# A change to a kernel

A Trainium2 kernel in raw Bass. Each change is traced through the code before it is run; then its result is given, and at the end why.

## The inputs

From the reference program:

~~~python
kernel_name = 'mk_cond_resid_d4_seqx_r4_f61d52'
~~~

The reference program's inputs, by name, type and shape:

~~~text
x: float32 [8, 256, 512]
cond_2048: float32 [8, 512]
L0_cond_Wq: float32 [256, 256]
L0_cond_Wk: float32 [256, 256]
L0_cond_Wv: float32 [256, 256]
L0_cond_b: float32 [1]
L1_cond_W_emb: float32 [512, 1024]
L1_cond_b_emb: float32 [1024]
L1_cond_g_norm: float32 [512]
L1_cond_W_qkv: float32 [512, 1536]
L1_cond_g_q: float32 [32]
L1_cond_g_k: float32 [32]
L1_cond_W_out: float32 [512, 512]
L2_cond_W_ih: float32 [512, 1536]
L2_cond_W_hh: float32 [512, 1536]
L2_cond_b_ih: float32 [1536]
L2_cond_b_hh: float32 [1536]
L3_cond_rms_weight: float32 [512]
L3_cond_Wk: float32 [512, 512]
L3_cond_Wo: float32 [512, 512]
L3_cond_ln_gamma: float32 [512]
L3_cond_ln_beta: float32 [512]
~~~

## The kernel

This version passes the check below. Parts that the changes do not touch are left out, as marked.

~~~python
from contextlib import ExitStack
import numpy as np
import concourse.bass as bass
from concourse import mybir
F32 = mybir.dt.float32
F16 = mybir.dt.float16
ALU = mybir.AluOpType
ACT = mybir.ActivationFunctionType
AX = mybir.AxisListType
P = 128
B, N, D = 8, 256, 512
H = 16
DH0 = N // H
DH1 = D // H
NC, DC = N // P, D // P
G = H // 4
MC = 3 * DC
NB = 8
TB = N // NB
EPS = 1e-6
QS = 32.0
LOGIT0 = 1.0 / (QS * QS * DH0 ** 0.5)
LOGIT1 = 1.0 / (QS * QS * DH1 ** 0.5)
ROW = 4096.0
MASKED = 60000.0
HS = 2.0 ** 11
WS = 2.0 ** 10
GS = HS * WS
IS = 2.0 ** 6
def build(nc, x, cond, Wq0, Wk0, Wv0, b0, W_emb, b_emb, g_norm, W_qkv, g_q, g_k, W_out,
          W_ih, W_hh, b_ih, b_hh, rms_w, Wk3, Wo3, gamma, beta, out):
    top = ExitStack()
    with top:
        def sem(name):
            return top.enter_context(nc.semaphore(name))
        def sb(ctx, name, shape, dt=F32):
            return ctx.enter_context(nc.sbuf_tensor(name, shape, dt))
        def scratch(name, shape, dt):
            return nc.dram_tensor(name, shape, dt, kind="Internal").ap()
# ... lines 40 to 42 left out
        pA, pB, pC, pD = [top.enter_context(nc.psum_tensor(f"bank_pair_{n}", [P, 2, 512], F32)) for n in "ABCD"]
        xT = sb(top, "xT", [P, DC, B, N])
# ... lines 45 to 60 left out
def as_f32(rep):
    return rep[:, :, :, :].rearrange("p n h d -> p (n h d)").bitcast(F32)
def key_weights(rep):
    start = DC * 3 * D
    return as_f32(rep)[:, start:start + DC * D].rearrange("p (c n) -> p c n", c=DC)
def attention(nc, sem, sb, x, cond, Wq0, Wk0, Wv0, b0, W_emb, b_emb, g_norm, W_qkv, g_q, g_k, W_out,
              mask_rows, parts0, parts1, pA, pB, pC, pD, xT, ident, condT, rep, W_ih, w_ih):
    w_in, w_ih_ld, w_ih_hi, w_ih_lo = w_ih
    with ExitStack() as ctx:
        def t(name, shape, dt=F32):
            return sb(ctx, name, shape, dt)
# ... lines 72 to 114 left out
        tick = t("tick", [P, 1])
# ... lines 116 to 130 left out
        with ExitStack() as prep:
# ... lines 132 to 136 left out
            def _(sp):
                for n, w in enumerate((Wq0, Wk0, Wv0)):
                    sp.dma_start(w0[n], w.rearrange("(c p) n -> p c n", p=P)).then_inc(c_w0, 16)
                sp.dma_start(cond_sb, cond).then_inc(c_cond, 16)
                sp.dma_start(xs[:, :, :], x[bass.ds(0, 1), :, :].rearrange("o (c p) d -> p (o c) d", p=P)).then_inc(ld_x, 16)
                we = W_emb.rearrange("(c p) n -> p c n", p=P)
                for n in range(2):
                    sp.dma_start(wemb[n], we[:, 2 * n:2 * n + 2, :]).then_inc(c_emb, 16)
                sp.wait_ge(c_rows, 2)
                sp.dma_start(mask_rows, rows[:, :, :]).then_inc(c_rows_out, 16)
            @block.scalar
            def _(act):
                nc.scalar.preload_act_table_set("natural_log_exp_and_others")
            @block.gpsimd
            def _(pool):
                pool.wait_ge(c_zero, 2)
                pool.affine_select(out=ident[:, :], in_=ident[:, :], compare_op=ALU.not_equal, fill=1.0,
                                   base=0, pattern=[[-1, P]], channel_multiplier=1).then_inc(c_diag, 1)
                pool.affine_select(out=low_sel[:, :], in_=low_sel[:, :], compare_op=ALU.not_equal, fill=1.0,
                                   base=-66, pattern=[[0, 1]], channel_multiplier=1).then_inc(c_diag, 1)
                for row in (65, 66):
                    pool.dma_start(bcol[row:row + 1, :], b0.rearrange("(a n) -> a n", a=1)).then_inc(c_bias, 16)
                pool.wait_ge(c_diag, 2)
                nc.gpsimd.memset(k_rep[:, :, :].bitcast(F32), 0.0).then_inc(c_fill, 1)
            @block.vector
            def _(dve):
# ... lines 163 to 177 left out
                for n in range(3):
                    src = (pA, pA, pB)[n][:, n % 2, :].rearrange("p (c o) -> p c o", c=NC)
                    nc.vector.tensor_copy(W0T[:, n, :, :], src).then_inc(c_copied, 1)
                dve.wait_ge(c_condt, 1)
                nc.vector.tensor_copy(condT[:, :, :], pC[:, 0, 0:DC * B].rearrange("p (c b) -> p c b", c=DC)).then_inc(c_copied, 1)
# ... lines 183 to 253 left out
        BESIDE = list(beside())
# ... lines 255 to 259 left out
        def _(sp):
            def load_x(b, first=False):
                if not first:
                    sp.wait_ge(v_ps, b)
                    sp.dma_start(xs[:, :, :], x[bass.ds(b, 1), :, :].rearrange("o (c p) d -> p (o c) d", p=P)).then_inc(ld_x, 16)
                    sp.wait_ge(kf_ok, b)
                sp.dma_start(mask_bc[:, :], cond[bass.ds(b, 1), :].broadcast_to([P, D])).then_inc(ld_mask, 16)
            def load_x1(b, first=False):
                if not first:
                    sp.wait_ge(res_ps, b)
                sp.dma_start(x1[:, :, :], x[bass.ds(b, 1), :, :].rearrange("o (c p) d -> p (o c) d", p=P)).then_inc(ld_x1, 16)
            def spread(b, first=False):
                if not first:
                    sp.wait_ge(st_ps, b * U0)
                sp.dma_start(k_rep[64:67, :, :], mask_rows[bass.ds(b, 1), :, :].rearrange("o r t -> (o r) t").unsqueeze(1)
                             .broadcast_to([3, H, D])).then_inc(ld_rows, 16)
                for i, (rep0, rows) in enumerate(((q_rep, ((0, 0), (0, 32), (1, 16), (1, 48))), (k_rep, ((2, 0), (2, 16), (3, 32), (3, 48))))):
                    for n, ready in ((0, q_hi_ok), (1, q_lo_ok)) if i == 0 else ((2, k_hi_ok), (3, k_lo_ok)):
                        sp.wait_ge(ready, b + 1)
                        sp.dma_start(parts0[n].rearrange("(c h) d t -> (h d) c t", c=2), part[n][:, :, :]).then_inc(st_parts, 16)
                    sp.wait_ge(st_parts, b * 64 + (i + 1) * 32)
                    for n, row in rows:
                        sp.dma_start(rep0[row:row + DH0, :, :], parts0[n].rearrange("h d t -> d h t")).then_inc(ld_rep, 16)
            def place_max(b):
                sp.wait_ge(max_ok, b + 1)
                sp.dma_start(q_rep[96:97, :, :].rearrange("o h (c t) -> o (h c) t", c=DC), max_row[:, :]).then_inc(ld_max, 16)
            def move_y(b):
                for g in range(G):
                    sp.wait_ge(y_ok, b * G + g + 1)
                    for j in range(4):
                        r = (4 * g + j) * DH0
                        sp.dma_start(y[r % P:r % P + DH0, r // P, :], y_pad[g % 2][32 * j:32 * j + DH0, :]).then_inc(ld_y[g % 2], 16)
            def spread1(e):
                Q, K = ((0, 0), (0, 64), (1, 32), (1, 96)), ((2, 0), (2, 32), (3, 64), (3, 96))
# ... lines 294 to 341 left out
            def project_v(half):
                for tc in range(2 * half, 2 * half + 2):
                    for c in range(NC):
                        last = nc.tensor.matmul(pC[:, tc // 2, (tc % 2) * N:(tc % 2) * N + N], xs[:, c, tc * P:tc * P + P],
                                                W0T[:, 2, c, :], start=(tc % 2 == 0 and c == 0), stop=(c == NC - 1),
                                                skip_group_check=True)
                if half == 1:
                    last.then_inc(v_ps, 1)
# ... lines 350 to 363 left out
            def max_to_row(b):
                pe.wait_ge(neg_max, b + 1)
                nc.tensor.matmul(pA[0:H * DC, 0, 0:P], head_max[:, :], ident[:, :], start=True, stop=True).then_inc(max_ps, 1)
# ... lines 367 to 372 left out
                def unit(u):
                    return u // 2 // DC, u // 2 % DC, slice(u % 2 * N, u % 2 * N + N)
                def weigh(u):
                    g, kc, queries = unit(u)
                    pe.wait_ge(exp_ok, b * U0 + (u + 1))
                    if u % (2 * DC) == 0 and g >= 2:
                        pe.wait_ge(y_ok, b * G + (g - 1))
                    for j in range(4):
                        last = nc.tensor.matmul(pC[32 * j:32 * j + 32, g % 2, queries], v_aug[:, kc, 4 * g + j, :],
                                                probs[u // 2 % 2][:, j, queries],
                                                start=(u % (2 * DC) == 0), stop=(kc == DC - 1), skip_group_check=True)
                    last.then_inc(pv_ps, 1)
# ... lines 385 to 426 left out
            def v_tokens(e, n):
                tc, c = n // DC, n % DC
                if n == 0:
                    pe.wait_ge(hln_ok, e * M8 + M8)
                if c == 0 and tc == 1:
                    pe.wait_ge(qn_ok, e * M8 + M8)
                last = nc.tensor.matmul(pD[:, tc, :], xnT[:, c, tc * P:tc * P + P], wqkv[:, c, 2 * D:3 * D],
                                        start=(c == 0), stop=(c == DC - 1))
                if n == NC * DC - 1:
                    last.then_inc(v1_ps, 1)
# ... lines 437 to 452 left out
            def max1_to_row(e):
                pe.wait_ge(neg_max1, e + 1)
                nc.tensor.matmul(pC[0:H * NC, 0, 0:P], head_max1[:, :], ident[:, :], start=True, stop=True).then_inc(max1_ps, 1)
# ... lines 456 to 481 left out
            def residual(e, oc):
                if oc == 0:
                    pe.wait_ge(oT_ok, e * G + G)
                o = pD[:, oc // 2, (oc % 2) * N:(oc % 2) * N + N]
                for tc in range(NC):
                    nc.tensor.matmul(o[:, tc * P:tc * P + P], x1[:, tc, oc * P:oc * P + P], ident[:, :],
                                     start=(oc % 2 == 0 and tc == 0), stop=False, skip_group_check=True)
                for c in range(DC):
                    last = nc.tensor.matmul(o, wout[:, c, oc * P:oc * P + P], oT[:, c, :], start=False, stop=(c == DC - 1),
                                            skip_group_check=True)
                if oc == DC - 1:
                    last.then_inc(res_ps, 1)
# ... lines 494 to 511 left out
            def film_chunk(m):
                for k in range(DC):
                    last = nc.tensor.matmul(pD[:, 0, m * B:m * B + B], wemb[k // 2][:, k % 2, m * P:m * P + P], condT[:, k, :],
                                            start=(m == 0 and k == 0), stop=(k == DC - 1), skip_group_check=True)
                last.then_inc(c_film, 1)
# ... lines 517 to 536 left out
        def _(act):
            def q_parts(b):
                act.wait_ge(q_ps, b + 1)
                nc.scalar.activation(q_hi[:, :, :], pA[:, :, :], ACT.Copy, scale=QS).then_inc(q_hi_ok, 1)
            def kv_parts(b):
                act.wait_ge(kf_ok, b + 1)
                nc.scalar.activation(k_hi[:, :, :], kf[:, :, :], ACT.Copy).then_inc(k_hi_ok, 1)
                act.wait_ge(v_ps, b + 1)
                nc.scalar.activation(v_aug[:, :, :, 0:DH0], pC[:, :, :].rearrange("p a (b h d) -> p (a b) h d", b=2, d=DH0),
                                     ACT.Copy).then_inc(v_ok, 1)
            def max_rows(b):
                act.wait_ge(max_ps, b + 1)
                nc.scalar.activation(max_row[:, :], pA[0:H * DC, 0, 0:P], ACT.Copy).then_inc(max_ok, 1)
            def attend(b):
                for u in range(U0):
                    act.wait_ge(st_ps, b * U0 + (u + 1))
                    if u >= 4:
                        act.wait_ge(pv_ps, b * U0 + (u - 3))
                    nc.scalar.activation(probs[u // 2 % 2][:, :, u % 2 * N:u % 2 * N + N],
                                         pair[u % 2][:, :, :].rearrange("p a (b t) -> p (a b) t", b=2), ACT.Exp, scale=LOGIT0).then_inc(exp_ok, 1)
                act.wait_ge(sums_ok, b * G + G)
                nc.scalar.activation(sums[:, :], sums[:, :], ACT.Ln).then_inc(log0_ok, 1)
                act.wait_ge(log0_ok, b + 1)
                nc.scalar.activation(sums[:, :], sums[:, :], ACT.Exp, scale=-1.0).then_inc(inv_ok, 1)
            def token_rms(e):
                for c in range(NC):
                    if c < NC - 1:
                        act.wait_ge(x1_ok, e * (NC - 1) + (c + 1))
                    else:
                        act.wait_ge(x1_last, e + 1)
                    nc.scalar.activation(xn[:, c, :], x1[:, c, :], ACT.Square, accum_out=sq_sum[:, c:c + 1]).then_inc(ss_ok, 1)
                act.wait_ge(ss_ok, e * 2 + 2)
                nc.scalar.activation(rstd[:, :], sq_sum[:, :], ACT.Ln, bias=eps_d[:, 0:1]).then_inc(sse_ok, 1)
                act.wait_ge(sse_ok, e + 1)
                nc.scalar.activation(rstd[:, :], rstd[:, :], ACT.Exp, scale=-0.5).then_inc(rstd_ok, 1)
            def qk_chunk(e, m):
                def head_rms(m):
                    act.wait_ge(hss_ps, e * M8 + (m + 1))
                    if m >= 2:
                        act.wait_ge(qn_ok, e * M8 + (m - 1))
                    nc.scalar.activation(head_rstd[m % 2][:, :], pD[:, 0, 0:N], ACT.Ln, bias=eps_h[:, 0:1]).then_inc(hln_ok, 1)
                    act.wait_ge(hln_ok, e * M8 + (m + 1))
                    nc.scalar.activation(head_rstd[m % 2][:, :], head_rstd[m % 2][:, :], ACT.Exp, scale=-0.5).then_inc(hrs_ok, 1)
                def hi_part(m):
                    if m == 0 and not isinstance(e, int):
                        act.wait_ge(st_parts, e * 64 + 128)
                    act.wait_ge(qn_ok, e * M8 + (m + 1))
                    nc.scalar.activation(hi1[:, m // DC, m % DC, :], qn[m % 2][:, :], ACT.Copy).then_inc(hi_ok, 1)
                if m < M8:
                    act.wait_ge(qk_ps, e * M8 + (m + 1))
# ... lines 587 to 595 left out
            def inverse1(e, g):
                act.wait_ge(pv1_ps, e * G + (g + 1))
                if g >= 1:
                    act.wait_ge(oT_ok, e * G + g)
                nc.scalar.activation(inv_sum[:, :], pD[:, g % 2, N:2 * N], ACT.Ln).then_inc(log1_ok, 1)
                act.wait_ge(log1_ok, e * G + (g + 1))
                nc.scalar.activation(inv_sum[:, :], inv_sum[:, :], ACT.Exp, scale=-1.0).then_inc(inv1_ok, 1)
            def steps(order, e, b):
                for kind, n in order:
# ... lines 605 to 608 left out
                    elif kind == "v" and n == NC * DC - 1:
                        act.wait_ge(v1_ps, e + 1)
                        nc.scalar.activation(v1[:, :, :], pD[:, :, :], ACT.Copy).then_inc(v1_ok, 1)
                    elif kind == "row1":
                        act.wait_ge(max1_ps, e + 1)
                        nc.scalar.activation(max1_row[:, :], pC[0:H * NC, 0, 0:P], ACT.Copy).then_inc(max1_ok, 1)
                    elif kind == "score1":
                        act.wait_ge(st1_ps, e * H + (n + 1))
# ... lines 617 to 637 left out
            for k in range(DC):
                nc.scalar.activation(w_in[:, 0, k, :], w_ih_f32[:, k, :], ACT.Copy, scale=WS).then_inc(w_ih_hi, 1)
            steps(ALONE1[ROW1:], B - 1, None)
        @block.vector
        def _(dve):
            def q_parts(b, first=False):
                dve.wait_ge(q_hi_ok, b + 1)
                nc.vector.scalar_tensor_tensor(out=q_lo[:, :, :], in0=pA[:, :, :], scalar=QS, in1=q_hi[:, :, :],
                                               op0=ALU.mult, op1=ALU.subtract).then_inc(q_lo_ok, 1)
                if not first:
                    add_last(b - 1)
                dve.wait_ge(ld_mask, b * 16 + 16)
                dve.wait_ge(k_ps, b + 1)
                for c in range(NC):
                    last = nc.vector.scalar_tensor_tensor(out=kf[:, c, :], in0=pB[:, c, :], scalar=QS, in1=mask_bc[:, :],
                                                          op0=ALU.mult, op1=ALU.mult)
                last.then_inc(kf_ok, 1)
            def k_part(b):
                dve.wait_ge(kf_ok, b + 1)
                dve.wait_ge(k_hi_ok, b + 1)
                nc.vector.tensor_tensor(k_lo[:, :, :], kf[:, :, :], k_hi[:, :, :], ALU.subtract).then_inc(k_lo_ok, 1)
            def attend(b):
                for g in range(G):
                    dve.wait_ge(pv_ps, b * U0 + 2 * DC * (g + 1))
                    if g >= 1:
                        dve.wait_ge(y_ok, b * G + g)
                    nc.vector.memset(tick[:, :], 0.0).then_inc(ticked, 1)
                    nc.vector.stream_shuffle(sums[:, :], pC[:, g % 2, :], [16 + n % 16 for n in range(32)]).then_inc(sums_ok, 1)
                    if g < G - 1:
# ... lines 667 to 672 left out
            def add_last(e):
                for n in range(2):
                    dve.wait_ge(ld_y[n], e * 128 + 128)
                dve.wait_ge(ld_x1, e * 16 + 16)
                nc.vector.tensor_tensor(x1[:, NC - 1, :], x1[:, NC - 1, :], y[:, NC - 1, :], ALU.add).then_inc(x1_last, 1)
            def normalise(e):
                dve.wait_ge(rstd_ok, e + 1)
                for c in range(NC):
                    nc.vector.tensor_scalar(xn[:, c, :], x1[:, c, :], rstd[:, c:c + 1], D ** 0.5, ALU.mult, ALU.mult).then_inc(xn_ok, 1)
            def tokens(e):
                dve.wait_ge(xnT_ps, e + 1)
                for c in range(DC):
                    nc.vector.tensor_scalar(xnT[:, c, :], pD[:, c // 2, (c % 2) * N:(c % 2) * N + N],
                                            film_scale[:, c, bass.ds(e, 1)], film_shift[:, c, bass.ds(e, 1)],
                                            ALU.mult, ALU.add).then_inc(xnT_ok, 1)
            def qk_chunk(e, m):
                def lo_part(m):
                    dve.wait_ge(hi_ok, e * M8 + (m + 1))
                    nc.vector.tensor_tensor(lo1[:, m // DC, m % DC, :], qn[m % 2][:, :], hi1[:, m // DC, m % DC, :],
                                            ALU.subtract).then_inc(lo_ok, 1)
                dve.wait_ge(hrs_ok, e * M8 + (m + 1))
                if m >= 2:
# ... lines 695 to 722 left out
            def residual(e):
                dve.wait_ge(res_ps, e + 1)
                dve.wait_ge(oT_ok, e * G + G)
                nc.vector.tensor_tensor(xT[:, :, bass.ds(e, 1), :].rearrange("p c o t -> p c (o t)"),
                                        pD[:, :, :].rearrange("p a (b t) -> p (a b) t", b=2), oT[:, :, :], ALU.add).then_inc(xT_ok, 1)
# ... lines 728 to 731 left out
            dve.wait_ge(c_b, 2)
            nc.vector.tensor_tensor(brow[64:67, :], bcol[64:67, :], brow[64:67, :], ALU.subtract).then_inc(c_b, 1)
            dve.wait_ge(c_b, 3)
            nc.vector.tensor_scalar(q_rep[64:67, :, :], q_rep[64:67, :, :], brow[64:67, 0:1], None, ALU.add).then_inc(c_b, 1)
# ... lines 736 to 763 left out
            for k in range(DC):
                dve.wait_ge(w_ih_hi, k + 1)
                nc.vector.scalar_tensor_tensor(out=w_in[:, 1, k, :], in0=w_ih_f32[:, k, :], scalar=WS, in1=w_in[:, 0, k, :],
                                               op0=ALU.mult, op1=ALU.subtract).then_inc(w_ih_lo, 1)
            steps(ALONE1[ROW1 + 1:], B - 1, None)
            residual(B - 1)
        @block.gpsimd
        def _(pool):
            pair_of_rows = float(np.array([ROW, ROW], np.float16).view(np.float32)[0])
            nc.gpsimd.memset(v_aug[:, :, :, DH0:], 1.0).then_inc(c_later, 1)
            for tile, v in ((bemb_c, b_emb), (gn_c, g_norm)):
                pool.dma_start(tile[:, :], v.rearrange("(c p) -> p c", p=P), allow_slow_non_contiguous=True).then_inc(c_vec, 16)
            pool.wait_ge(c_later, 1)
            nc.gpsimd.memset(k_rep[96:97, :, :].bitcast(F32), pair_of_rows).then_inc(c_later, 1)
            pool.wait_ge(c_later, 2)
            nc.gpsimd.memset(max1_rows[:, :, :].bitcast(F32), 0.0).then_inc(c_later, 1)
            for j in range(4):
                for tile, v in ((gq, g_q), (gk, g_k)):
                    pool.dma_start(tile[32 * j:32 * j + 32, :], v.rearrange("(p a) -> p a", a=1)).then_inc(c_vec, 16)
            with pool.Fori(0, B) as b:
                pool.wait_ge(ld_x1, b * 16 + 16)
                for c in range(NC - 1):
                    for n in range(2):
                        pool.wait_ge(ld_y[n], b * 128 + 64 * (c + 1))
                    nc.gpsimd.tensor_tensor(x1[:, c, :], x1[:, c, :], y[:, c, :], ALU.add).then_inc(x1_ok, 1)
def recurrence(nc, sem, sb, W_ih, W_hh, b_ih, b_hh, Wk3, Wo3, pA, pB, pC, pD, xT, ident, condT, rep, w_ih, woT, block_sums,
               norm, norm_from):
    with ExitStack() as ctx:
        def t(name, shape, dt=F32):
            return sb(ctx, name, shape, dt)
# ... lines 794 to 798 left out
        gi_n = t("gi_n", [P, N + 1 + TB, DC, B])
        X_PART = DC * B * TB
        x_part = gi_n[:, :, :, :].rearrange("p t c b -> p (t c b)")[:, (TB + 1) * DC * B:].bitcast(F16)
        def x_rows(blk, part, first, chunks):
            return x_part[:, bass.ds(blk * (2 * X_PART) + (part * X_PART + first * B * TB), chunks * B * TB)]
        bias_in = t("bias_in", [P, MC])
# ... lines 805 to 819 left out
        tick = t("tick2", [P, 1])
# ... lines 821 to 826 left out
        x_hi, x_lo, later_hi, later_lo, gi_ps, gi_out, begun, seeded, zeros = (
            sem("gru_" + n) for n in ("x_hi", "x_lo", "later_hi", "later_lo", "gi_ps", "gi_out", "begun", "seeded", "zeros"))
# ... lines 829 to 831 left out
        n_in, h_un, x_add, ticked = (sem("gru_" + n) for n in ("n_in", "h_un", "x_add", "ticked"))
        block = ctx.enter_context(nc.Block())
        CHUNKS = (range(0, 1), range(1, DC))
        SLICE = (slice(0, 1), slice(1, DC))
# ... lines 836 to 839 left out
        BLOCKS = N // TB
        BODY = 2
        TURN = 8
        ROWS = MC * TURN // TB
        TERMS = 4 * DC
        SHARE = ROWS * TERMS // TURN
        RZ = 2 * DC
        W_HH_FROM = 3
        def halves(ps):
            return ps.rearrange("p (c s b) -> p c b s", s=2, b=B)
        def blocks(eng, step, product):
            with eng.Fori(0, BLOCKS - 1) as blk:
                with eng.Fori(0, TB // TURN) as q:
                    for j in range(TURN):
                        step(blk * TB + q * TURN + j, j % 2, blk)
                        product(blk + 1, q, j)
            with eng.Fori(0, TB // BODY) as k:
                for j in range(BODY):
                    step(k * BODY + (N - TB + j), j, BLOCKS - 1)
        def row_chunk(q, i):
            return q + RZ if i == ROWS - 1 else q * (ROWS - 1) + i
        def ended(j):
            return [i for i in range(ROWS) if j * SHARE < (i + 1) * TERMS <= (j + 1) * SHARE]
        @block.sync
        def _(sp):
            sp.dma_start(bih_c[:, :], b_ih.rearrange("(c p) -> p c", p=P), allow_slow_non_contiguous=True).then_inc(b_ld, 16)
            sp.dma_start(bhh_c[:, :], b_hh.rearrange("(c p) -> p c", p=P), allow_slow_non_contiguous=True).then_inc(b_ld, 16)
            sp.dma_start(staged, W_hh.rearrange("(c p) n -> p c n", p=P)).then_inc(w_ld, 16)
            for tile, w in ((wk, Wk3), (wo, Wo3)):
                sp.dma_start(tile, w.rearrange("(c p) n -> p c n", p=P)).then_inc(wko_ld, 16)
            *columns, gamma_bc, norm_ld = norm
            cond, rms_w, beta, gamma = norm_from
            for tile, row in zip(columns, (cond[1:2, :].rearrange("a n -> (a n)"), rms_w, beta)):
                sp.dma_start(tile[:, :], row.rearrange("(c p) -> p c", p=P), allow_slow_non_contiguous=True).then_inc(norm_ld, 16)
            sp.dma_start(gamma_bc[:, :], gamma.rearrange("(a n) -> a n", a=1).broadcast_to([P, D])).then_inc(norm_ld, 16)
        @block.tensor
        def _(pe):
            def input_product(blk, m, n, bank):
                k, w, part = n // 4, n // 2 % 2, n % 2
                return nc.tensor.matmul(bank, w_in[w][:, k, bass.ts(m, P)], x_rows(blk, part, k, 1), start=(n == 0), stop=(n == TERMS - 1))
            def step(step, j, blk):
                pe.wait_ge(seeded, step * 6 + 5)
                def gate(ps, first, part, ks):
                    for c in CHUNKS[part]:
                        o = (c - CHUNKS[part][0]) * 2 * B
                        for k in ks:
                            for w in w_part:
                                last = nc.tensor.matmul(ps[part][:, o:o + 2 * B], w[:, k, (first + c) * P:(first + c) * P + P],
                                                        moving[:, k, :, :].rearrange("p s b -> p (s b)"), start=False,
                                                        stop=(k == DC - 1), skip_group_check=True)
                    return last
                pe.wait_ge(lo_done, step * 2 + 1)
                for ps, first in ((pR, 0), (pN, 2 * DC), (pZ, DC)):
                    for part in range(2):
                        if ps is pZ and part == 1:
                            pe.wait_ge(seeded, step * 6 + 6)
                        gate(ps, first, part, CHUNKS[0])
                pe.wait_ge(lo_done, step * 2 + 2)
                for part in range(2):
                    for ps, first, done in ((pR, 0, r_ps), (pN, 2 * DC, n_ps), (pZ, DC, z_ps)):
                        gate(ps, first, part, CHUNKS[1]).then_inc(done, 1)
            def product(blk, q, j):
                if j == 0:
                    pe.wait_ge(later_lo, blk)
                for at in range(j * SHARE, (j + 1) * SHARE):
                    i, n = at // TERMS, at % TERMS
                    if n == 0 and i == 0:
                        pe.wait_ge(gi_out, blk * MC + q * ROWS)
                    if n == 0 and i >= 2:
                        pe.wait_ge(gi_out, blk * MC + q * ROWS + (i - 1))
                    last = input_product(blk, row_chunk(q, i), n, pG[i % 2])
                    if n == TERMS - 1:
                        last.then_inc(gi_ps, 1)
            def first_products(m):
                if m >= 2:
                    pe.wait_ge(gi_out, m - 1)
                for n in range(TERMS):
                    if m == 0 and n % 4 == 0:
                        pe.wait_ge(x_lo, n // 4 + 1)
                    last = input_product(0, m, n, pG[m % 2])
                last.then_inc(gi_ps, 1)
            def transpose(n):
                w, bank = ((wk, pA), (wk, pB), (wo, pC), (wo, pA))[n]
                if n == 3:
                    pe.wait_ge(wT_ok, 1)
                for hf in range(2):
                    kc = 2 * (n % 2) + hf
                    for hc in range(DC):
                        last = nc.tensor.transpose(bank[:, hf, hc * P:hc * P + P], w[:, kc, hc * P:hc * P + P], ident[:, :])
                last.then_inc(wT_ps, 1)
# ... lines 930 to 946 left out
        def _(act):
            for k in range(DC):
                nc.scalar.activation(x_rows(0, 0, k, 1).rearrange("p (b t) -> p b t", b=B), xT[:, k, :, 0:TB], ACT.Copy).then_inc(x_hi, 1)
            nc.scalar.preload_act_table_set("sigmoid_and_others")
            def seed(step, kind, part):
                c0, c1 = SLICE[part].start, SLICE[part].stop
                if kind == "n":
                    ps, src = pN, bias_hn[:, c0:c1, :]
                else:
                    first = DC if kind == "z" else 0
                    ps, src = pZ if kind == "z" else pR, gi_rz[:, bass.ds(step, 1), first + c0:first + c1, :].rearrange("p o c b -> p (o c) b")
                nc.scalar.activation(ps[part].rearrange("p (c s b) -> p c s b", s=2, b=B),
                                     src.unsqueeze(2).broadcast_to([P, c1 - c0, 2, B]), ACT.Copy).then_inc(seeded, 1)
            def step(step, j, blk):
                def gate(kind, part):
                    src, dst, ready, done, func = {
                        "r": (r_pre, r_gate, r_sum, r_ok, ACT.Sigmoid), "z": (z_pre, z_gate, z_sum, z_ok, ACT.Sigmoid),
                        "n": (n_pre, cand, n_sum, n_ok, ACT.Tanh)}[kind]
                    act.wait_ge(ready, step * 2 + (part + 1))
                    nc.scalar.activation(dst[:, SLICE[part], :], src[:, SLICE[part], :], func, scale=1.0 / GS).then_inc(done, 1)
                gate("r", 0)
                gate("z", 0)
                seed(step + 1, "r", 0)
                gate("r", 1)
                gate("n", 0)
                seed(step + 1, "z", 0)
                seed(step + 1, "r", 1)
                seed(step + 1, "n", 0)
                act.wait_ge(n_mul, step * 2 + 2)
                seed(step + 1, "n", 1)
                gate("n", 1)
                gate("z", 1)
                seed(step + 1, "z", 1)
            def evacuate(blk, count, m, bank, is_n):
                act.wait_ge(gi_ps, blk * MC + count)
                src = bank.rearrange("p (b t) -> p b t", b=B)
                if is_n:
                    dst, scale = gi_n[:, bass.ts(blk, TB), bass.ds(m - RZ, 1), :], GS / WS
                else:
                    dst, scale = gi_rz[:, bass.ts(blk, TB), bass.ds(m, 1), :], GS / 2 / WS
                nc.scalar.activation(dst.rearrange("p t o b -> p b (t o)"), src, ACT.Identity, bias=bias_in[:, bass.ds(m, 1)],
                                     scale=scale).then_inc(gi_out, 1)
            def product(blk, q, j):
                for i in ended(j):
                    evacuate(blk, q * ROWS + (i + 1), row_chunk(q, i), pG[i % 2], i == ROWS - 1)
                if j == TURN - 2:
                    act.wait_ge(gi_out, blk * MC + q * ROWS + (ROWS - 1))
            act.wait_ge(b_ok, 4)
            for m in range(MC):
                if W_HH_FROM <= m < W_HH_FROM + DC:
                    k = m - W_HH_FROM
                    if k == 0:
                        act.wait_ge(w_ld, 16)
                    nc.scalar.activation(w_part[0][:, k, :], staged[:, k, :], ACT.Copy, scale=WS).then_inc(w_hi, 1)
                evacuate(0, m + 1, m, pG[m % 2], m >= RZ)
            act.wait_ge(begun, 1)
            act.wait_ge(gi_out, MC)
            act.wait_ge(zeros, 1)
            for kind in "rnz":
                for part in range(2):
                    seed(0, kind, part)
            blocks(act, step, product)
        @block.vector
        def _(dve):
            for k in range(DC):
                dve.wait_ge(x_hi, k + 1)
                nc.vector.tensor_tensor(x_rows(0, 1, k, 1).rearrange("p (b t) -> p b t", b=B), xT[:, k, :, 0:TB], x_rows(0, 0, k, 1).rearrange('p (b t) -> p b t', b=B), ALU.subtract).then_inc(x_lo, 1)
            dve.wait_ge(b_ld, 32)
            nc.vector.tensor_tensor(bias_in[:, 0:RZ], bih_c[:, 0:RZ], bhh_c[:, 0:RZ], ALU.add).then_inc(b_ok, 1)
            nc.vector.tensor_scalar(bias_in[:, RZ:], bih_c[:, RZ:], GS, None, ALU.mult).then_inc(b_ok, 1)
            nc.vector.tensor_scalar(bias_hn[:, :, :], bhh_c[:, RZ:].unsqueeze(2).broadcast_to([P, DC, B]), GS / 2, None, ALU.mult).then_inc(b_ok, 1)
            dve.wait_ge(b_ok, 3)
            nc.vector.tensor_scalar(bias_in[:, 0:RZ], bias_in[:, 0:RZ], GS / 2, None, ALU.mult).then_inc(b_ok, 1)
            nc.vector.tensor_scalar(state[1][:, :, :], condT[:, :, :], HS, None, ALU.mult).then_inc(h_ok, 1)
            for part in range(2):
                nc.vector.tensor_scalar(moving[:, SLICE[part], 0, :], condT[:, SLICE[part], :], HS, None, ALU.mult).then_inc(hi_done, 1)
            dve.wait_ge(h_ok, 1)
            for part in range(2):
                dve.wait_ge(hi_done, part + 1)
                nc.vector.tensor_tensor(moving[:, SLICE[part], 1, :], state[1][:, SLICE[part], :], moving[:, SLICE[part], 0, :],
                                        ALU.subtract).then_inc(lo_done, 1)
            for k in range(DC):
                dve.wait_ge(w_hi, k + 1)
                nc.vector.scalar_tensor_tensor(out=w_part[1][:, k, :], in0=staged[:, k, :], scalar=WS, in1=w_part[0][:, k, :],
                                               op0=ALU.mult, op1=ALU.subtract).then_inc(w_lo, 1)
            for n, (w, bank) in enumerate(((wkT, pA), (wkT, pB), (woT, pC), (woT, pA))):
                dve.wait_ge(wT_ps, n + 1)
                kc = 2 * (n % 2)
                nc.vector.tensor_copy(w[:, :, kc * P:kc * P + 2 * P].rearrange("p h (f k) -> p f h k", f=2),
                                      bank[:, :, :].rearrange("p f (h k) -> p f h k", h=DC)).then_inc(wT_ok, 1)
            def step(step, j, blk):
                old, new = state[1 - j % 2], state[j % 2]
                def sum_r(part):
                    dve.wait_ge(r_ps, step * 2 + (part + 1))
                    nc.vector.tensor_reduce(r_pre[:, SLICE[part], :], halves(pR[part]), AX.X, ALU.add).then_inc(r_sum, 1)
                def sum_z(part):
                    dve.wait_ge(z_ps, step * 2 + (part + 1))
                    nc.vector.tensor_reduce(z_pre[:, SLICE[part], :], halves(pZ[part]), AX.X, ALU.add).then_inc(z_sum, 1)
                def mul_n(part):
                    dve.wait_ge(n_ps, step * 2 + (part + 1))
                    dve.wait_ge(r_ok, step * 2 + (part + 1))
                    nc.vector.tensor_tensor(n_terms[:, SLICE[part], 0:2, :], pN[part].rearrange("p (c s b) -> p c s b", s=2, b=B),
                                            r_gate[:, SLICE[part], :].unsqueeze(2).broadcast_to([P, len(CHUNKS[part]), 2, B]),
                                            ALU.mult).then_inc(n_mul, 1)
                def sum_n(part):
                    if part == 0:
                        dve.wait_ge(n_in, step + 1)
                    dve.wait_ge(n_mul, step * 2 + (part + 1))
                    nc.vector.tensor_reduce(n_pre[:, SLICE[part], :], n_terms[:, SLICE[part], :, :].rearrange("p c s b -> p c b s"), AX.X,
                                            ALU.add).then_inc(n_sum, 1)
                def kept(part):
                    dve.wait_ge(z_ok, step * 2 + (part + 1))
                    nc.vector.tensor_tensor(z_old[:, SLICE[part], :], z_gate[:, SLICE[part], :], old[:, SLICE[part], :], ALU.mult).then_inc(zh_ok, 1)
                def taken(part):
                    if part == 0:
                        dve.wait_ge(n_ok, step * 2 + 1)
                    nc.vector.scalar_tensor_tensor(out=z_new[:, SLICE[part], :], in0=z_gate[:, SLICE[part], :], scalar=1.0,
                                                   in1=cand[:, SLICE[part], :], op0=ALU.subtract, op1=ALU.mult).then_inc(zn_ok, 1)
                def new_state(part):
                    dve.wait_ge(zn_ok, step * 2 + (part + 1))
                    for out, done in ((moving[:, SLICE[part], 0, :], hi_done), (new[:, SLICE[part], :], st_ok)):
                        nc.vector.scalar_tensor_tensor(out=out, in0=z_new[:, SLICE[part], :], scalar=-HS, in1=z_old[:, SLICE[part], :],
                                                       op0=ALU.mult, op1=ALU.add).then_inc(done, 1)
                def lo_part(part):
                    dve.wait_ge(st_ok, step * 2 + (part + 1))
                    nc.vector.tensor_tensor(moving[:, SLICE[part], 1, :], new[:, SLICE[part], :], moving[:, SLICE[part], 0, :],
                                            ALU.subtract).then_inc(lo_done, 1)
                sum_r(0)
                dve.wait_ge(x_add, step + 1)
                sum_z(0)
                mul_n(0)
                sum_r(1)
                sum_n(0)
                kept(0)
                mul_n(1)
                taken(0)
                sum_n(1)
                sum_z(1)
                new_state(0)
                lo_part(0)
                kept(1)
                taken(1)
                new_state(1)
                lo_part(1)
            def nothing(*_):
                pass
            blocks(dve, step, nothing)
        @block.gpsimd
        def _(pool):
            def input_n(step):
                nc.gpsimd.tensor_copy(n_terms[:, :, 2, :], gi_n[:, bass.ds(step, 1), :, :].rearrange("p o c b -> p (o c) b")).then_inc(n_in, 1)
            def step(step, j, blk):
                pool.wait_ge(lo_done, step * 2 + 4)
                input_n(step + 1)
                pool.wait_ge(x_add, step + 2)
                nc.gpsimd.tensor_tensor(unscaled[:, :, :], state[j % 2][:, :, :], unit[:, :, :], ALU.mult).then_inc(h_un, 1)
                pool.wait_ge(h_un, step + 1)
                xt = xT[:, :, :, bass.ds(step, 1)].rearrange("p c b o -> p c (b o)")
                nc.gpsimd.tensor_tensor(xt, xt, unscaled[:, :, :], ALU.add).then_inc(x_add, 1)
                pool.wait_ge(x_add, step + 3)
                pool.wait_ge(summed, step + 1)
                nc.gpsimd.tensor_tensor(tick[:, :], unit[:, 0, 0:1], unit[:, 0, 0:1], ALU.mult).then_inc(ticked, 1)
                total = block_sums[:, :, :, bass.ds(blk, 1)].rearrange("p c b o -> p c (b o)")
                nc.gpsimd.tensor_tensor(total, total, xt, ALU.add).then_inc(summed, 1)
            def product(blk, q, j):
                if j == TURN - 2:
                    pool.wait_ge(gi_out, blk * MC + q * ROWS + ROWS)
            nc.gpsimd.memset(block_sums[:, :, :, :], 0.0).then_inc(summed, 1)
            nc.gpsimd.memset(unit[:, :, :], 1.0 / HS).then_inc(x_add, 1)
            nc.gpsimd.memset(gi_n[:, N:N + 1, :, :], 0.0).then_inc(x_add, 1)
            nc.gpsimd.memset(gi_rz[:, N:, :, :], 0.0).then_inc(zeros, 1)
            with pool.Fori(1, BLOCKS) as blk:
                src = xT[:, :, :, bass.ts(blk, TB)]
                hi, lo = (x_rows(blk, n, 0, DC).rearrange("p (c b t) -> p c b t", c=DC, b=B) for n in range(2))
                nc.gpsimd.tensor_copy(hi, src).then_inc(later_hi, 1)
                pool.wait_ge(later_hi, blk)
                nc.gpsimd.tensor_tensor(lo, src, hi, ALU.subtract).then_inc(later_lo, 1)
            pool.wait_ge(later_lo, BLOCKS - 1)
            pool.wait_ge(gi_out, MC)
            input_n(0)
            blocks(pool, step, product)
def block_attention(nc, sem, sb, out, pA, pB, pC, pD, xT, ident, wkT, woT, block_sums, norm, w_in):
    R = B * NB
    query_c, rms_c, beta_c, gamma_bc, norm_ld = norm
    with ExitStack() as ctx:
        def t(name, shape, dt=F32):
            return sb(ctx, name, shape, dt)
        query = t("query", [P, DC])
        ones = t("ones", [P, P])
        eps_d = t("eps_d3", [P, 1])
        eps_1 = t("eps_1", [P, 1])
        tick = t("tick3", [P, 2 * NC])
        key_sq = t("key_sq", [P, DC, 2, R])
        key_rstd = t("key_rstd", [P, R])
        score = t("score", [P, B, NB])
        smax = t("smax", [P, B])
        sden = t("sden", [P, B])
        block_proj = t("block_proj", [P, DC, R])
        weighted = t("weighted", [P, DC, B, NB])
        projT = t("projT", [P, DC, B])
        xp = t("xp", [P, DC, B, N])
        xb = t("xb", [P, DC, B, N])
        stats = [t(f"stats{n}", [P, NC, 6]) for n in range(2)]
        mv = [t(f"mv{n}", [P, NC, 2]) for n in range(2)]
        ln_rstd = [t(f"ln_rstd{n}", [P, NC]) for n in range(2)]
        ln_shift = [t(f"ln_shift{n}", [P, NC]) for n in range(2)]
        places = w_in[:, :, :, :].rearrange("p s c n -> p (s c n)").bitcast(F32)
        places = [places[:, n * NC * D:(n + 1) * NC * D].rearrange("p (c d) -> p c d", c=NC) for n in range(4)]
        ln, ln_g = places[0:2], places[2:4]
        res = t("res", [P, B, NC, D])
        ones_ok, qw_ok, key_ps, sq_ok, dot_ok, sum_ps, rs_ok, sm, bp_ps, bp_ok, wt_ok, pj_ok, xb_act, xb_dve, xp_dve, xp_act, xp_pool = (
            sem("blk_" + n) for n in ("ones", "qw", "key_ps", "sq", "dot", "sum_ps", "rs", "sm", "bp_ps", "bp", "wt", "pj",
                                      "xb_act", "xb_dve", "xp_dve", "xp_act", "xp_pool"))
        y_ps, xb_ps, st_ok, mv_ok, log_ok, rstd_ok, shift_ok, ln_ok, g_ok, res_ok, stored, ticked = (
            sem("norm_" + n) for n in ("y_ps", "xb_ps", "st", "mv", "log", "rstd", "shift", "ln", "g", "res", "stored", "ticked"))
        block = ctx.enter_context(nc.Block())
        banks = ((pA, pB), (pC, pD))
        XP = ((range(0, 2), xp_dve), (range(2, 5), xp_act), (range(5, B), xp_pool))
        XB_ACT = DC // 2
        LAST = B // 2 - 1
        @block.sync
        def _(sp):
            with sp.Fori(0, B) as b:
                for tc in range(NC):
                    sp.wait_ge(res_ok, b * NC + (tc + 1))
                    sp.dma_start(out[bass.ds(b, 1), tc * P:tc * P + P, :].rearrange("o p d -> p (o d)"),
                                 res[:, bass.ds(b, 1), tc, :].rearrange("p o d -> p (o d)")).then_inc(stored, 16)
            sp.wait_ge(stored, 16 * B * NC)
        @block.tensor
        def _(pe):
# ... lines 1177 to 1183 left out
            def project_sums(kc):
                for c in range(DC):
                    last = nc.tensor.matmul(pC[:, 0, kc * R:kc * R + R], woT[:, c, kc * P:kc * P + P], sumsT[c],
                                            start=(kc == 0 and c == 0), stop=(c == DC - 1), skip_group_check=True)
                return last
# ... lines 1189 to 1198 left out
            last.then_inc(bp_ps, 1)
            def tile_of(src, bank, b, tc):
                for c in range(DC):
                    last = nc.tensor.transpose(bank[:, tc, c * P:c * P + P], src[:, c, b, tc * P:tc * P + P], ident[:, :])
                return last
            def projected(b):
                for elements, done in XP:
                    if b in elements:
                        pe.wait_ge(done, (b + 1 - elements[0]) * DC)
            pe.wait_ge(xb_act, XB_ACT)
            pe.wait_ge(xb_dve, DC - XB_ACT)
            def with_beta(b):
                for tc in range(NC):
                    if b >= 2:
                        pe.wait_ge(res_ok, b * NC + tc - 3)
                    tile_of(xb, banks[b % 2][1], b, tc).then_inc(xb_ps, 1)
# ... lines 1215 to 1218 left out
            def with_projection(b):
                projected(b)
                for tc in range(NC):
                    if b >= 2:
                        pe.wait_ge(ln_ok, b * NC + tc - 3)
                    tile_of(xp, banks[b % 2][0], b, tc).then_inc(y_ps, 1)
# ... lines 1225 to 1230 left out
        def _(act):
# ... lines 1232 to 1236 left out
            for c in range(XB_ACT):
                if c == 1:
# ... lines 1239 to 1242 left out
                    act.wait_ge(bp_ps, 1)
                    nc.scalar.activation(block_proj[:, :, :], pC[:, 0, 0:DC * R].rearrange("p (c r) -> p c r", c=DC), ACT.Copy).then_inc(bp_ok, 1)
                    act.wait_ge(sm, 3)
                    nc.scalar.activation(score[:, :, :], score[:, :, :], ACT.Exp).then_inc(sm, 1)
                nc.scalar.activation(xb[:, c, :, :], xT[:, c, :, :], ACT.Identity, bias=beta_c[:, c:c + 1]).then_inc(xb_act, 1)
            act.wait_ge(pj_ok, 1)
            for b in XP[1][0]:
                for c in range(DC):
                    nc.scalar.activation(xp[:, c, b, :], xT[:, c, b, :], ACT.Identity, bias=projT[:, c, b:b + 1]).then_inc(xp_act, 1)
            with act.Fori(0, B // 2) as i:
                for n in range(2):
# ... lines 1254 to 1262 left out
        def _(dve):
# ... lines 1264 to 1273 left out
            for c in range(XB_ACT, DC):
                if c == DC - 1:
# ... lines 1276 to 1280 left out
                    dve.wait_ge(sm, 2)
                    nc.vector.tensor_tensor(score[:, :, :], score[:, :, :], smax[:, :].unsqueeze(2).broadcast_to([P, B, NB]), ALU.subtract).then_inc(sm, 1)
                nc.vector.tensor_scalar(xb[:, c, :, :], xT[:, c, :, :], beta_c[:, c:c + 1], None, ALU.add).then_inc(xb_dve, 1)
            dve.wait_ge(sm, 4)
            nc.vector.tensor_reduce(sden[:, :], score[:, :, :], AX.X, ALU.add).then_inc(sm, 1)
# ... lines 1286 to 1296 left out
            for b in XP[0][0]:
                for c in range(DC):
                    nc.vector.tensor_scalar(xp[:, c, b, :], xT[:, c, b, :], projT[:, c, b:b + 1], None, ALU.add).then_inc(xp_dve, 1)
            def statistics(i, n):
                for tc in range(NC):
                    dve.wait_ge(y_ps, i * 2 * NC + (n * NC + tc + 1))
                    nc.vector.bn_stats(stats[n][:, tc, :], banks[n][0][:, tc, :]).then_inc(st_ok, 1)
                for tc in range(NC):
                    dve.wait_ge(st_ok, i * 2 * NC + (n * NC + tc + 1))
                    nc.vector.memset(tick[:, n * NC + tc:n * NC + tc + 1], 0.0).then_inc(ticked, 1)
                    nc.vector.bn_aggr(mv[n][:, tc, :], stats[n][:, tc, :]).then_inc(mv_ok, 1)
            def shift(i, n):
                dve.wait_ge(rstd_ok, i * 2 + (n + 1))
                nc.vector.scalar_tensor_tensor(out=ln_shift[n][:, :], in0=mv[n][:, :, 0:1].rearrange("p c o -> p (c o)"), scalar=-1.0,
                                               in1=ln_rstd[n][:, :], op0=ALU.mult, op1=ALU.mult).then_inc(shift_ok, 1)
            def result(i, n):
                for tc in range(NC):
                    if tc == 0:
                        dve.wait_ge(xb_ps, i * 2 * NC + (n * NC + NC))
                    dve.wait_ge(g_ok, i * 2 * NC + (n * NC + tc + 1))
                    nc.vector.tensor_tensor(res[:, bass.ds(i * 2 + n, 1), tc, :].rearrange("p o d -> p (o d)"), banks[n][1][:, tc, :],
                                            ln_g[n][:, tc, :], ALU.add).then_inc(res_ok, 1)
# ... lines 1319 to 1328 left out
        @block.gpsimd
        def _(pool):
            pool.wait_ge(pj_ok, 1)
            for b in XP[2][0]:
                for c in range(DC):
                    nc.gpsimd.tensor_tensor(xp[:, c, b, :], xT[:, c, b, :], projT[:, c, b:b + 1].broadcast_to([P, N]), ALU.add).then_inc(xp_pool, 1)
            with pool.Fori(0, B // 2) as i:
                for n in range(2):
                    for tc in range(NC):
                        pool.wait_ge(ln_ok, i * 2 * NC + (n * NC + tc + 1))
                        nc.gpsimd.tensor_tensor(ln_g[n][:, tc, :], ln[n][:, tc, :], gamma_bc[:, :], ALU.mult).then_inc(g_ok, 1)
_INS = ['x', 'cond_2048', 'L0_cond_Wq', 'L0_cond_Wk', 'L0_cond_Wv', 'L0_cond_b', 'L1_cond_W_emb', 'L1_cond_b_emb', 'L1_cond_g_norm',
        'L1_cond_W_qkv', 'L1_cond_g_q', 'L1_cond_g_k', 'L1_cond_W_out', 'L2_cond_W_ih', 'L2_cond_W_hh', 'L2_cond_b_ih', 'L2_cond_b_hh',
        'L3_cond_rms_weight', 'L3_cond_Wk', 'L3_cond_Wo', 'L3_cond_ln_gamma', 'L3_cond_ln_beta']
def kernel(**inputs):
# ... lines 1344 to 1349 left out
    for name in _INS:
        a = _np.ascontiguousarray(inputs[name])
        arrays[f"in_{name}_dram"] = a
        args.append(nc.dram_tensor(f"in_{name}_dram", a.shape, _mybir.dt.from_np(a.dtype), kind="ExternalInput").ap())
    args.append(nc.dram_tensor("out_0_dram", (B, N, D), F32, kind="ExternalOutput").ap())
# ... lines 1355 to 1358 left out
~~~

## The check

Each version is built for the chip and then run in the instruction-level simulator with its race detector on. The run must end, and the outputs must be finite and agree with the reference within bounds. A version can fail by a data race, a semaphore race, a deadlock, NaN or inf, wrong values, a read of memory that it has not written, or a refusal by the build. The simulator fills memory that was never written with NaN and refuses most reads of bytes that still belong to an earlier tile. The race detector takes semaphore waits and drains, with what follows from them, as order. Queue order serves between TensorE's matmuls and transposes, except in the row-tile case below; on another engine it does not order a compute instruction's write after an earlier compute instruction's read, whatever the distance. It also counts as data races, when nothing orders them, two engines on one PSUM bank and 32-partition quadrant, reads included; two matmuls from different row tiles of one tiling mode into one bank and quadrant; and two Pool instructions in which different Q7 cores both read or both write the same 16 partitions, the cores being counted from each operand's start partition. A wait on an engine's compute instruction covers its earlier compute instructions. Most reads of SBUF or PSUM bytes last written under another tensor's name are refused, padding included.

## Change 1, to the kernel above

~~~diff
--- before.py
+++ after.py
@@ -998,6 +998,9 @@
                     if k == 0:
                         act.wait_ge(w_ld, 16)
                     nc.scalar.activation(w_part[0][:, k, :], staged[:, k, :], ACT.Copy, scale=WS).then_inc(w_hi, 1)
+                if m + 1 < BLOCKS:
+                    nc.scalar.activation(x_rows(m + 1, 0, 0, DC).rearrange("p (c b t) -> p c b t", c=DC, b=B), xT[:, :, :, bass.ts(m + 1, TB)],
+                                         ACT.Copy).then_inc(later_hi, 1)
                 evacuate(0, m + 1, m, pG[m % 2], m >= RZ)
             act.wait_ge(begun, 1)
             act.wait_ge(gi_out, MC)
@@ -1025,15 +1028,24 @@
                 dve.wait_ge(hi_done, part + 1)
                 nc.vector.tensor_tensor(moving[:, SLICE[part], 1, :], state[1][:, SLICE[part], :], moving[:, SLICE[part], 0, :],
                                         ALU.subtract).then_inc(lo_done, 1)
+            def split(blk):
+                dve.wait_ge(later_hi, blk)
+                hi, lo = (x_rows(blk, n, 0, DC).rearrange("p (c b t) -> p c b t", c=DC, b=B) for n in range(2))
+                nc.vector.tensor_tensor(lo, xT[:, :, :, bass.ts(blk, TB)], hi, ALU.subtract).then_inc(later_lo, 1)
+            for blk in range(1, 4):
+                split(blk)
             for k in range(DC):
                 dve.wait_ge(w_hi, k + 1)
                 nc.vector.scalar_tensor_tensor(out=w_part[1][:, k, :], in0=staged[:, k, :], scalar=WS, in1=w_part[0][:, k, :],
                                                op0=ALU.mult, op1=ALU.subtract).then_inc(w_lo, 1)
+            split(4)
             for n, (w, bank) in enumerate(((wkT, pA), (wkT, pB), (woT, pC), (woT, pA))):
                 dve.wait_ge(wT_ps, n + 1)
                 kc = 2 * (n % 2)
                 nc.vector.tensor_copy(w[:, :, kc * P:kc * P + 2 * P].rearrange("p h (f k) -> p f h k", f=2),
                                       bank[:, :, :].rearrange("p f (h k) -> p f h k", h=DC)).then_inc(wT_ok, 1)
+                if n + 5 < BLOCKS:
+                    split(n + 5)
             def step(step, j, blk):
                 old, new = state[1 - j % 2], state[j % 2]
                 def sum_r(part):
@@ -1113,14 +1125,8 @@
                     pool.wait_ge(gi_out, blk * MC + q * ROWS + ROWS)
             nc.gpsimd.memset(block_sums[:, :, :, :], 0.0).then_inc(summed, 1)
             nc.gpsimd.memset(unit[:, :, :], 1.0 / HS).then_inc(x_add, 1)
-            nc.gpsimd.memset(gi_n[:, N:N + 1, :, :], 0.0).then_inc(x_add, 1)
+            nc.gpsimd.memset(tick[:, :], 0.0).then_inc(x_add, 1)
             nc.gpsimd.memset(gi_rz[:, N:, :, :], 0.0).then_inc(zeros, 1)
-            with pool.Fori(1, BLOCKS) as blk:
-                src = xT[:, :, :, bass.ts(blk, TB)]
-                hi, lo = (x_rows(blk, n, 0, DC).rearrange("p (c b t) -> p c b t", c=DC, b=B) for n in range(2))
-                nc.gpsimd.tensor_copy(hi, src).then_inc(later_hi, 1)
-                pool.wait_ge(later_hi, blk)
-                nc.gpsimd.tensor_tensor(lo, src, hi, ALU.subtract).then_inc(later_lo, 1)
             pool.wait_ge(later_lo, BLOCKS - 1)
             pool.wait_ge(gi_out, MC)
             input_n(0)
~~~

### Trace

1. Hunks in order.
 - ACT: seven `activation(..., ACT.Copy)` into `x_rows(m + 1, 0, 0, DC)` for m = 0..6, each incrementing `later_hi`, placed before `evacuate(0, m + 1, ...)`.
 - DVE: `split(blk)` waits `later_hi` ≥ blk, writes the lo half and increments `later_lo`. It runs for 1..3 before the `w_lo` loop, for 4 after it, and for 5, 6, 7 after weight copies n = 0, 1, 2.
 - Pool: the second `x_add` increment moves from a memset of `gi_n[:, N:N + 1]` to a memset of `tick`. The Pool loop that made hi and lo goes.

2. Geometry of the hi/lo area. A `gi_n` row holds DC * B = 32 fp32, and `x_part` starts at row TB + 1 = 33. X_PART = 1024 fp16 = 512 fp32 = 16 rows, so block blk has hi in rows 33 + 32·blk to 48 + 32·blk and lo in the next 16. Block 0 takes rows 33..64, block 1 65..96, block 6 225..256, block 7 257..288. The tensor has 256 + 1 + 32 = 289 rows, so the last block ends at its last row, in bounds.

3. Do the new ACT writes collide with neighbours? During the m loop, `evacuate(0, ...)` writes rows 0..31 of `gi_n` for m >= RZ, and `first_products` reads block 0 in rows 33..64. The new copies write hi rows from 65 up. They are disjoint from both, and from `w_part` and `staged`.

4. Are the operands legal? The ACT source `xT[:, :, :, bass.ts(m + 1, TB)]` is fp32 [P, 4, 8, 32] and the output fp16 of the same shape, all in SBUF from partition 0. The seeds already use three free dims on ACT. On DVE, `mul_n` uses three free dims in `tensor_tensor`, and the block 0 lo subtraction mixes fp32 and fp16 inputs as `split` does. Both SBUF inputs of `split` start in quadrant 0, so the quadrant condition that the Trainium skill's VectorE page warns about is not met. The Trainium skill puts relu, copy and identity in every activation set, so Copy after `preload_act_table_set("sigmoid_and_others")` is served.

5. Is each hi read only after its write? ACT is the only incrementer of `later_hi`: value 1 follows block 1, value 4 block 4, value 7 block 7. `dve.wait_ge(later_hi, blk)` therefore covers the right block. `later_lo` now comes from DVE alone, in order 1..7. The PE wait `pe.wait_ge(later_lo, blk)` before product(blk) covers lo directly and hi through DVE's own wait. No second incrementer meets either wait.

6. Can the interleaving deadlock? ACT issues hi(1) at m = 0, before `evacuate(0, 1, ...)`. hi(2) comes after evacuation 0, which needs `gi_ps` ≥ 1; hi(4) after evacuation 2; hi(7) after evacuation 5, needing `gi_ps` ≥ 6. The PE main sequence, which places `transpose` against `first_products`, lies in left-out lines. The suspicion is that `transpose(3)`, waiting on `wT_ok` ≥ 1, could stand before the needed products.
 The printed code bounds this. Before the change, the first `wT_ok` copy stood behind the DVE loop waiting for `w_hi` = 4. ACT makes `w_hi` 4 at m = 6 (W_HH_FROM = 3, k = 3), also after evacuation 5. Thus the first six products already had to be reachable without `wT_ok`. split(1..4) need at most evacuation 2.

7. The later splits in that cycle. split(5) and split(6) need hi from m = 4 and m = 5, before `w_hi` 4. split(7) needs the hi at m = 6, issued directly after the `w_hi` 4 activation with no wait between. DVE has passed `w_hi` ≥ 4 by then, so hi(7) can always complete. DVE reaches weight copy n = 3 with no dependence beyond those it had. Pool's `later_lo` ≥ 7 is fed by split(7), which follows copy n = 2; that copy waits only for `wT_ps` 3, and transposes 0..2 show no wait on Pool. The cycle does not form.

8. Does Pool's update of `xT` overtake the new readers? In `step`, Pool adds into `xT` at token step. Before `blocks(pool, ...)` it waits `later_lo` ≥ 7. That covers all DVE reads, block 0's included since they are earlier on DVE, and the ACT reads through `later_hi`. The wait stayed when the loop went.

9. Does a later evacuation overwrite hi/lo still in use? Evacuation of block 1 writes rows 32..63, block 0's area. Evacuation of block 2 writes 64..95: block 0's last row and most of block 1. Evacuation of block 7 writes 224..255, inside blocks 5 and 6. Each waits `gi_ps` from a product that follows all reads of the earlier blocks, and that product waited for `later_lo`, so DVE's reads and writes there are complete too. The x area of the block being multiplied starts at row 33 + 32·blk, above the evacuated rows.

10. Who now writes row N = 256? The last `input_n(step + 1)`, at step 255, reads it. Row 256 is the last row of block 6's lo half, so split(6) writes it under the name `gi_n`. In the old code the Pool loop also overwrote the zero there. Pool's `later_lo` ≥ 7 orders the read. Could the bits be NaN as fp32? A finite fp16 has its upper bits at most 0x7BFF, so the fp32 exponent is never all ones. The value lands in `n_terms[:, :, 2, :]` after the last use of that slot.

11. Does moving the `x_add` increment break a count? Two initial increments remain: the `unit` memset and the `tick` memset. Step 0's `pool.wait_ge(x_add, 2)` still covers `unit` before it is read. The `tick` memset is followed by a `tensor_tensor` write of the same bytes behind `pool.wait_ge(x_add, step + 3)`, so the two writes are ordered. `gi_rz` and `zeros` are untouched.

12. Do the values stay the same? hi is fp16 of x, and lo is x minus the stored hi, as for block 0; the products use the same rows.

13. Weighing: no fault emerges. The riskiest new access is DVE's reading of ACT's hi blocks between PE-dependent copies. It is closed against races by `dve.wait_ge(later_hi, blk)`, and against deadlock by the older `dve.wait_ge(w_hi, k + 1)`, which already needed the same six evacuations. Pool's update of `xT` is closed by `pool.wait_ge(later_lo, BLOCKS - 1)`. The forecast is that the version passes.

Verdict before the run: it passes the check (chance of passing: 91 in 100).

### Result

The version passed the check.

## Why change 1 passed

A near version failed with a data race:

~~~text
RaceCondition: Single-core race (core 0)
WRITE(gi_n) without proper synchronization with prior op WRITE(gi_n) which is Pool instruction #42, but this WRITE is only synchronized with Pool instructions through #39.
Prior Instruction I-6204 :  PL Memset out=[dt.float32@gi_n_set+8192:[[9248, 128], [1, 32]]] mode=Const constant=0  update:S[gru_x_add]++1
Current Instruction I-5712 : DVE TensorTensor wait:S[gru_later_hi]>=6 out=[dt.float16@gi_n_set+15424:[[18496, 128], [1, 1024]]] in=[dt.float32@xT_set+192:[[8192, 128], [256, 32], [1, 32]], dt.float16@gi_n_set+14400:[[18496, 128], [1, 1024]]] op=AluOpType.subtract  update:S[gru_later_lo]++1
~~~

From that version to this one:

~~~diff
--- before.py
+++ after.py
@@ -1126,5 +1126,5 @@
             nc.gpsimd.memset(block_sums[:, :, :, :], 0.0).then_inc(summed, 1)
             nc.gpsimd.memset(unit[:, :, :], 1.0 / HS).then_inc(x_add, 1)
-            nc.gpsimd.memset(gi_n[:, N:N + 1, :, :], 0.0).then_inc(x_add, 1)
+            nc.gpsimd.memset(tick[:, :], 0.0).then_inc(x_add, 1)
             nc.gpsimd.memset(gi_rz[:, N:, :, :], 0.0).then_inc(zeros, 1)
             pool.wait_ge(later_lo, BLOCKS - 1)
~~~

The weakest place is row N = 256 of `gi_n`. Lo of block 6 occupies rows 241 to 256 (the message's fp16 offset 15424 is 7712 fp32, row 241), so `split(6)` on DVE writes it. In the near version Pool also zeroed it with `memset(gi_n[:, N:N + 1, :, :], 0.0)` (fp32 offset 8192, row 256). DVE waited on `later_hi` ≥ 6, now raised by ACT, and was ordered behind Pool only through #39, while the memset is #42. A late memset would have erased row 256, the low parts of chunk 3 for b = 6 and 7 (not run).

The rule comes from the message: two engines' writes to the same bytes need a semaphore order. In the kernel before change 1 both writes were Pool's, with `pool.wait_ge(later_hi, blk)` between them, which covers the earlier memset.

This version's `nc.gpsimd.memset(tick[:, :], 0.0).then_inc(x_add, 1)` leaves `split(6)` as row 256's writer here and keeps `x_add` at 2 before step 0. Pool's `input_n(256)` still reads initialised bytes, behind `pool.wait_ge(later_lo, BLOCKS - 1)`.

On a chip. No chip run of this version is shown, and a pass in the simulator leaves that open.

The trace in hindsight. Steps 2 and 10 decided it: block 6 ends at row 256 and `split(6)` writes it, with the read ordered by `later_lo` ≥ 7. Step 11 closed the moved increment. The trace did not name the Pool memset against DVE write that the moved line avoids; step 13 ranked the ACT to DVE handover as riskiest.

Step 10 is false in "upper bits at most 0x7BFF": negative finite values reach 0xFBFF. The exponent field is still never all ones, so its conclusion holds.

Step 6 met left-out PE order and bounded it by `w_hi`, needing `gi_ps` ≥ 6 before and after. The pass settles the deadlock doubt for the simulator.

To carry over. When work moves from one engine to another, list every remaining write of the old engine to the same bytes, initialising memsets included, and check that a wait orders each against the new writer; if one is dropped, keep its semaphore count.
